# A change to a kernel

A Trainium2 kernel in raw Bass. Each change is traced through the code before it is run; then its result is given, and at the end why.

## The inputs

The reference program's inputs, by name, type and shape:

~~~text
x: float32 [6250, 256]
src: int32 [106250]
dst: int32 [106250]
edge_attr_16: float32 [106250, 16]
edge_attr_4: float32 [106250, 4]
edge_attr_64: float32 [106250, 64]
L0_gnn_W_up0: float32 [64, 64]
L0_gnn_W_up1: float32 [64, 64]
L0_gnn_M1: float32 [16, 64]
L0_gnn_M2: float32 [64, 64]
L0_gnn_M3: float32 [64, 64]
L0_gnn_M4: float32 [64, 256]
L0_gnn_W_lin0: float32 [64, 64]
L0_gnn_W_lin1: float32 [64, 64]
L0_gnn_Wsc0: float32 [64, 64]
L0_gnn_Wsc1: float32 [64, 64]
L0_gnn_Wc0: float32 [64, 5]
L0_gnn_Wc1: float32 [64, 4]
L0_gnn_WB0: float32 [64, 64]
L0_gnn_WB1: float32 [64, 64]
L0_gnn_gamma0: float32 [64]
L0_gnn_beta0: float32 [64]
L0_gnn_gamma1: float32 [64]
L1_gnn_W_src: float32 [256, 256]
L1_gnn_gamma: float32 [256]
L1_gnn_beta: float32 [256]
L2_gnn_W: float32 [256, 256]
L2_gnn_W_e: float32 [64, 256]
L2_gnn_att_src: float32 [8, 32]
L2_gnn_att_dst: float32 [8, 32]
L2_gnn_att_edge: float32 [8, 32]
L2_gnn_bias: float32 [256]
L2_gnn_gamma: float32 [256]
L2_gnn_beta: float32 [256]
L3_gnn_W: float32 [256, 256]
L3_gnn_att_src: float32 [8, 32]
L3_gnn_att_dst: float32 [8, 32]
L3_gnn_bias: float32 [256]
L3_gnn_gamma: float32 [256]
L3_gnn_beta: float32 [256]
~~~

## The kernel

This version passes the check below. Parts that the changes do not touch are left out, as marked.

~~~python
from contextlib import ExitStack
import numpy as np
import concourse.bass as bass
from concourse import mybir
F32 = mybir.dt.float32
BF16 = mybir.dt.bfloat16
I32 = mybir.dt.int32
ALU = mybir.AluOpType
ACT = mybir.ActivationFunctionType
AX = mybir.AxisListType
DVE = mybir.EngineType.DVE
PE = mybir.EngineType.PE
ds = bass.ds
P = 128
# ... lines 15 to 21 left out
ST = ET + NT
Z = 7
SP_ = Z * P
C = 64
H, CH = 8, 32
HW = CH + 1
TW = H * HW
# ... lines 29 to 34 left out
U = 16
NB = ST // U
U2 = 8
NB2 = ST // U2
UC = 8
# ... lines 40 to 46 left out
        self.sem, self.base, self.n = sem, 0, 0
    def inc(self, ins, by=1):
# ... lines 49 to 105 left out
def later(i):
    return not isinstance(i, int) or i > 0
def reach(eng, sem, value):
    if not isinstance(value, int) or value > 0:
        eng.wait_ge(sem, value)
# ... lines 111 to 116 left out
class Projection:
    names = ["w", "fold", "st", "ag", "ep", "sq", "rc", "h", "tr", "ht", "mm", "o", "st0", "st1", "kp", "sum", "sc"]
    def __init__(self, nc, k, tag, s, es, outputs, width, split=False, att=None, self_score=False):
        self.nc, self.k, self.outputs, self.split, self.att, self.self_score = nc, k, outputs, split, att, self_score
        self.S = {n: s[tag + n] for n in self.names}
        def sb(name, shape):
            return es.enter_context(nc.sbuf_tensor(tag + name, shape, F32))
# ... lines 124 to 138 left out
        self.psT = es.enter_context(nc.psum_tensor(tag + "psT", [P, 2, 512], F32))
# ... lines 140 to 148 left out
        nc, S, b = self.nc, self.S, t % 2
# ... lines 150 to 162 left out
        nc, S, k, at = self.nc, self.S, self.k, slice(t * G, (t + 1) * G)
# ... lines 164 to 169 left out
        nc, S, k = self.nc, self.S, self.k
# ... lines 171 to 188 left out
    def copy(self, eng, n, scalar=False):
        eng.wait_ge(self.S["tr"], n + 1)
        reach(eng, self.S["mm"], n - 1)
        to, of = self.hT[:, n % 2, :, :].rearrange("p q c -> p (q c)"), self.psT[:, n % 2, 0:2 * P]
# ... lines 193 to 209 left out
        nc, S, t = self.nc, self.S, n // G
# ... lines 211 to 232 left out
        nc, S, w = self.nc, self.S, self.w
# ... lines 234 to 266 left out
def prepare(nc, k, load_weights):
# ... lines 268 to 272 left out
    with es:
        S = {n: s["prep_" + n] for n in names + soft}
        def sb(name, shape, dt=F32):
            return es.enter_context(nc.sbuf_tensor("prep_" + name, shape, dt))
# ... lines 277 to 295 left out
        tf = sb("tf", [P, Z])
# ... lines 297 to 304 left out
        use = sb("use", [P, Z])
# ... lines 306 to 316 left out
        by = sb("by", [NB, 5, U])
# ... lines 318 to 446 left out
        def _(pe):
            def turned():
# ... lines 449 to 464 left out
                nc.tensor.transpose(ps[2][:, 64:64 + NB], usew[:, :], k.ident[0:NB, 0:NB]).then_inc(S["tr"], 1)
# ... lines 466 to 481 left out
        def _(v):
# ... lines 483 to 555 left out
            nc.vector.tensor_copy(metaT[:, :], ps[1][0:4 * Z, 3 * P:4 * P]).then_inc(S["me"], 1)
# ... lines 557 to 587 left out
            nc.vector.tensor_copy(metaT2[:, :], ps[0][0:2 * Z, 0:P]).then_inc(S["me"], 1)
            project(SECOND, THIRD)
            K = U + 1
# ... lines 591 to 638 left out
def project(nc, k, tag, load_weights, weight_loads, outputs, width, split=False, att=None, self_score=False):
    names = ["w", "h", "tr", "ht", "mm", "o", "sum", "fold", "st0", "st1", "kp", "sc"]
    es, s = scope(nc, [tag + n for n in names])
    with es:
        S = {n: s[tag + n] for n in names}
        def sb(name, shape, dt=F32):
            return es.enter_context(nc.sbuf_tensor(tag + name, shape, dt))
# ... lines 646 to 656 left out
        psT = es.enter_context(nc.psum_tensor(tag + "psT", [P, 2, 512], F32))
# ... lines 658 to 710 left out
        def _(pe):
# ... lines 712 to 714 left out
            def turn(t, b):
# ... lines 716 to 719 left out
                ins.then_inc(S["tr"], 1)
            def multiply(t, b):
# ... lines 722 to 730 left out
                ins.then_inc(S["mm"], 1)
# ... lines 732 to 737 left out
        def _(v):
# ... lines 739 to 756 left out
            def copy(t, b):
                v.wait_ge(S["tr"], t + 1)
                reach(v, S["mm"], t - 1)
                nc.vector.tensor_copy(hT[:, b, :, :].rearrange("p q c -> p (q c)"),
                                      psT[:, b, 0:2 * P]).then_inc(S["ht"], 1)
# ... lines 762 to 769 left out
            if att:
                c = Count(S["sc"])
                def step(ins):
                    c.inc(ins)
                    v.wait_ge(c.sem, c.value())
# ... lines 775 to 785 left out
def aggregate(nc, k, tag, w_e, att_edge):
# ... lines 787 to 789 left out
    with es:
        S = {n: s[tag + n] for n in names + ["gat0", "gat1", "gat2", "gat3"]}
        def sb(name, shape, dt=F32):
            return es.enter_context(nc.sbuf_tensor(tag + name, shape, dt))
        def pt(name, shape):
            return es.enter_context(nc.psum_tensor(tag + name, shape, F32))
        W = D + 1
        RING = 6
        NF = (ET + EU - 1) // EU
        idx = [sb(f"idx{b}", [P, U2], I32) for b in range(4)]
        rows = [sb(f"rows{b}", [P, U2, W]) for b in range(4)]
        sel = [sb(f"sel{b}", [P, U2, P]) for b in range(4)]
# ... lines 802 to 808 left out
        psA = pt("psA", [P, RING, 512])
# ... lines 810 to 846 left out
        def _(g):
            def gather(t, c, i, left):
                b, n = c % 4, turns(c, i)
                g.wait_ge(i_sem[b], n * 16 + 16)
                if later(n):
                    g.wait_ge(S["mm"], (t - 3) * U2)
                g.sem_inc(S["go"], 1)
# ... lines 854 to 859 left out
        def _(pe):
            def turn(t, b, n):
                pe.wait_ge(f_sem[b], n * 16 + (32 if isinstance(t, int) and t == NF - 1 else 16))
# ... lines 863 to 871 left out
            def multiply(t, c, i, left):
# ... lines 873 to 875 left out
                pe.wait_ge(S["sel"], t + 1)
                pe.wait_ge(r_sem[b], n * per + per)
                for u in range(U2):
                    reach(pe, S["acc"], t * U2 + (u + 1 - RING))
                    nc.tensor.matmul(psA[:, (c * U2 + u) % RING, 0:W], sel[b][:, u, :], rows[b][:, u, :], start=True,
                                     stop=True).then_inc(S["mm"], 1)
# ... lines 882 to 887 left out
        def _(a):
            def leave(t, b, n):
                a.wait_ge(S["ft"], t + 1)
                reach(a, S["em"], t - 3)
                nc.scalar.activation(fT[:, b, :], psF[:, :], ACT.Copy).then_inc(S["fe"], 1)
# ... lines 893 to 901 left out
            def one_hot(t, b):
# ... lines 903 to 908 left out
                nc.scalar.activation(sel[b][:, :, :], sel[b][:, :, :], ACT.Relu, bias=k.ones[:, 0:1], scale=-1.0
                                     ).then_inc(S["sel"], 1)
# ... lines 911 to 923 left out
        def _(v):
            for b in range(4):
                nc.vector.memset(rows[b][:, :, D:], 1.0).then_inc(S["cl"], 1)
            nc.vector.memset(k.acc[:, :, :], 0.0).then_inc(S["cl"], 1)
# ... lines 928 to 937 left out
            def add(t, c, i, left):
                _, at = nc.values_load_multi_w_load_instructions(
                    k.node_tile[0:1, ds(t * U2, U2)], engines=[DVE], min_val=0, max_val=NT - 1,
                    skip_runtime_bounds_check_because="made in prepare() from counts of at most NT - 1")
                for u in range(U2):
                    v.wait_ge(S["mm"], t * U2 + (u + 1))
                    if u == 0 and isinstance(t, int) and t == 0:
                        v.wait_ge(S["cl"], 5)
                    else:
                        v.wait_ge(S["acc"], t * U2 + u)
                    to = wide(k.acc[:, ds(at[u], 1), :])
                    nc.vector.tensor_tensor(to, to, psA[:, (c * U2 + u) % RING, 0:W], ALU.add).then_inc(S["acc"], 1)
            eras(v, add)
            v.wait_ge(S["acc"], ST)
            nc.vector.tensor_copy(k.deg[:, :], k.acc[:, :, D]).then_inc(S["deg"], 1)
            v.wait_ge(S["deg"], 1)
def convolve(nc, k, tag):
# ... lines 955 to 960 left out
    with es:
        S = {n: s[tag + n] for n in names + gats}
        def sb(name, shape, dt=F32):
            return es.enter_context(nc.sbuf_tensor(tag + name, shape, dt))
        def pt(name, shape):
            return es.enter_context(nc.psum_tensor(tag + name, shape, F32))
# ... lines 967 to 969 left out
        rows = [sb(f"rows{b}", [P, 2, 4, D]) for b in range(2)]
        sel = [sb(f"sel{b}", [P, UC, P]) for b in range(2)]
# ... lines 972 to 983 left out
        psT = pt("psT", [P, 2, 2, 2, D])
        psA = pt("psA", [P, 2, 2, D])
# ... lines 986 to 1026 left out
        def _(g):
            for w in (m1, m2, m3):
                g.memset(w[:], 0.0).then_inc(S["wf"], 1)
            def gather(t, b, i):
                g.wait_ge(i_sem[b], i * 16 + 16)
                for m in range(2):
                    if later(i):
                        g.wait_ge(S["x"], t * 2 + (m - 3))
                    g.sem_inc(S["go"], 1)
# ... lines 1036 to 1041 left out
        def _(a):
            def stage(q, t, b):
# ... lines 1044 to 1049 left out
                to = (rT, r1, r2, r3)[q][b]
                nc.scalar.activation(to[:, :], psM[:, b, 0:P] if q == 0 else psM[:, b, :],
                                     ACT.Copy if q == 0 else ACT.Silu).then_inc(S[("rx", "a1", "a2", "a3")[q]], 1)
            def spread(t, b, i, m):
                if m == 0:
                    a.wait_ge(ls_sem[b], i * 16 + 16)
                a.wait_ge(g_sem[b][m], i * 64 + 64)
                reach(a, S["msg"], t * 2 + (m - 1))
                for n in range(4):
                    row = rows[b][:, m, place(n), :].rearrange("p (k c) -> p k c", c=C)
                    for x in range(3):
                        ins = nc.scalar.activation(z[:, m, place(n), 1 + x:5 + x:3, :], row[:, 0:2 + x:1 + x, :],
                                                   ACT.Copy, scale=sh[b][:, 4 * m + n, 1 + x:2 + x])
                ins.then_inc(S["z"], 1)
            def scale(t, b, i, m):
                if m == 0:
                    a.wait_ge(S["sel"], t + 1)
# ... lines 1067 to 1100 left out
        def _(pe):
# ... lines 1102 to 1108 left out
            def layer(q, t, b):
                before, out = (("rx", "m1"), ("a1", "m2"), ("a2", "m3"))[q - 1]
                pe.wait_ge(S[before], t + 1)
# ... lines 1112 to 1119 left out
            def last_layer(t, b, m):
# ... lines 1121 to 1123 left out
                for q in range(2):
                    for u in range(2):
                        half = slice(u * C, u * C + C)
# ... lines 1127 to 1129 left out
            def multiply(t, b, m):
                pe.wait_ge(S["msg"], t * 2 + (m + 1))
                pe.wait_ge(S["sk"], t * 2 + (m + 1))
                for q in range(2):
# ... lines 1134 to 1143 left out
                    ins.then_inc(S["mm"], 1)
# ... lines 1145 to 1172 left out
        def _(v):
            nc.vector.memset(k.acc[:, :, 0:D], 0.0).then_inc(S["cl"], 1)
# ... lines 1175 to 1177 left out
            def select(t, b, i):
                reach(v, S["sk"], (t - 1) * 2)
                reach(v, S["mm"], (t - 1) * 4)
                nc.vector.tensor_tensor(sel[b][:, :, :], k.iota[:, :].unsqueeze(1).broadcast_to([P, UC, P]),
                                        k.dst_in[:, ds(t * UC, UC)].unsqueeze(2).broadcast_to([P, UC, P]),
                                        ALU.is_equal).then_inc(S["sel"], 1)
            def products(t, b, i, m):
# ... lines 1185 to 1201 left out
                nc.vector.tensor_tensor(pr[:, 1, :, 0, :], tp[:, :, 3, :], zs[:, :, 0, :], ALU.mult).then_inc(S["msg"], 1)
            def tiles_of(at, n):
                return nc.values_load_multi_w_load_instructions(
                    k.node_tile[0:1, ds(at, n)], engines=[DVE], min_val=0, max_val=NT - 1,
                    skip_runtime_bounds_check_because="made in prepare() from counts of at most NT - 1")[1]
            def add(t, m, at):
                for q in range(2):
                    v.wait_ge(S["mm"], t * 4 + (2 * m + q + 1))
                    for u in range(2):
                        if isinstance(t, int) and t + m + q + u == 0:
                            v.wait_ge(S["cl"], 1)
                        else:
                            v.wait_ge(S["acc"], t * UC + (4 * m + 2 * q + u))
                        to = wide(k.acc[:, ds(at[2 * q + u], 1), 0:D])
                        nc.vector.tensor_tensor(to, to, psA[:, q, u, :], ALU.add).then_inc(S["acc"], 1)
            select(0, 0, 0)
            def body(t, b, i):
                first = isinstance(t, int) and t == 0
# ... lines 1220 to 1229 left out
            v.wait_ge(S["acc"], ST)
def contract(nc, k, tag):
    names = ["w", "skip0", "skip1", "tr", "at", "lin", "a", "sq", "c", "b", "out", "o"]
    es, s = scope(nc, [tag + n for n in names])
    with es:
        S = {n: s[tag + n] for n in names}
        def sb(name, shape):
            return es.enter_context(nc.sbuf_tensor(tag + name, shape, F32))
        def pt(name, shape):
            return es.enter_context(nc.psum_tensor(tag + name, shape, F32))
# ... lines 1240 to 1246 left out
        A = sb("A", [P, 2, 4, 512])
# ... lines 1248 to 1252 left out
        psT = pt("psT", [P, 2, 512])
# ... lines 1254 to 1280 left out
        def _(pe):
            pe.wait_ge(S["w"], 16 * 12)
            def turn(g, h):
# ... lines 1284 to 1288 left out
                ins.then_inc(S["tr"], 1)
# ... lines 1290 to 1319 left out
        def _(a):
            def leave(g, h):
                a.wait_ge(S["tr"], 2 * g + h + 1)
# ... lines 1323 to 1327 left out
            def mapped(g):
                a.wait_ge(S["lin"], 2 * g + len(halves(g)))
                reach(a, S["b"], g - 1)
                rows, cols = shape(g)
# ... lines 1332 to 1342 left out
        def _(v):
            v.wait_ge(S["w"], 16 * 12)
            chain = Count(S["c"])
            def step(ins):
                chain.inc(ins)
                v.wait_ge(chain.sem, chain.value())
            def stt(out, in0, scalar, in1, op0, op1):
                return nc.vector.scalar_tensor_tensor(out=out, in0=in0, scalar=scalar, in1=in1, op0=op0, op1=op1)
            def polynomials(g):
                rows, cols = shape(g)
                b = g % 2
                a0, w, p0, p1 = A[rows, b, 0, cols], vv[rows, cols], q0[rows, cols], q1[rows, cols]
                def of(c, n):
# ... lines 1356 to 1372 left out
                stt(B[rows, b, 0, cols], w, of(c0, 2), p0, ALU.mult, ALU.add).then_inc(S["b"], 1)
# ... lines 1374 to 1392 left out
def batch_norm(nc, k, tag, gammas, betas, vectors):
# ... lines 1394 to 1397 left out
    with es:
        S = {n: s[tag + n] for n in names}
        if not vectors:
            S |= {f"g{b}": s[f"{tag}g{b}"] for b in range(2)}
        def sb(name, shape):
            return es.enter_context(nc.sbuf_tensor(tag + name, shape, F32))
# ... lines 1404 to 1463 left out
        def _(pe):
            def total(t, b, i, more):
                if not vectors:
                    pe.wait_ge(S["y"], t + 1)
                first = t == 0
                for g in range(G):
                    n = LN if t * G + g == NT - 1 else P
                    ins = nc.tensor.matmul(ps[:, 0, 0:D], k.ones[0:n, :], row(t * G + g)[0:n, :], start=first and g == 0,
                                           stop=not more and g == G - 1)
# ... lines 1473 to 1475 left out
            def total2(t, b, i, more):
                pe.wait_ge(S["sq"], t + 1)
                first = t == 0
                for g in range(G):
                    n = LN if t * G + g == NT - 1 else P
                    ins = nc.tensor.matmul(ps[:, 1, 0:D], k.ones[0:n, :], sq[0:n, b, g, :], start=first and g == 0,
                                           stop=not more and g == G - 1)
# ... lines 1483 to 1486 left out
        def _(v):
# ... lines 1488 to 1510 left out
            def center(t, b, i):
                out = k.acc[:, t * G:(t + 1) * G, 0:wd]
# ... lines 1513 to 1516 left out
            if vectors:
# ... lines 1518 to 1521 left out
                nc.vector.tensor_scalar(scale[:, C:D].rearrange("p (x c) -> p x c", x=3),
                                        std[:, 0:C].unsqueeze(1).broadcast_to([P, 3, C]),
# ... lines 1524 to 1547 left out
                    nc.vector.scalar_tensor_tensor(out=x, in0=tt[:, b], scalar=0.0, in1=x, op0=ALU.max,
                                                   op1=ALU.add).then_inc(S["x"], 1)
            for t in range(NG + 1):
                if t < NG:
                    apply(t, t % 2, t // 2)
                if t >= 1:
                    residual(t - 1, (t - 1) % 2, (t - 1) // 2)
# ... lines 1555 to 1568 stand in the diff
            return es.enter_context(nc.psum_tensor(tag + name, shape, F32))
        idx = [sb(f"idx{b}", [P, U], I32) for b in range(3)]
        rows = [sb(f"rows{b}", [P, U, RW]) for b in range(3)]
        bc = sb("bc", [P, U * P], BF16)
        ln = [sb(f"ln{b}", [HU, LW], BF16) for b in range(3)]
        LU = LW if own else LW - P
        hd = [sb(f"hd{b}", [1, HD]) for b in range(3)]
        ae = [sb(f"ae{b}", [HU, P]) for b in range(3)] if edge else None
        oneT = sb("oneT", [P, U * P], BF16)
        sel = sb("sel", [P, U, P])
        z = sb("z", [P, H, U])
        zz = sb("zz", [HU, P])
        sc = sb("sc", [HU, P])
        fwd = sb("fwd", [HU, P])
        loc = sb("loc", [HU, P])
        m1 = sb("m1", [HU, P])
        mx = sb("mx", [HU, P])
        df = sb("df", [HU, P])
        tf = sb("tf", [1, H, K])
        tb = sb("tb", [1, H, K])
        of = sb("of", [1, H, K])
        ob = sb("ob", [1, H, K])
        inc = sb("inc", [1, 2, HU])
        cin = sb("cin", [HU, 2])
        arg = sb("arg", [1, H])
        al = sb("al", [1, H])
        minus = sb("minus", [1, H])
        if own:
# ... lines 1597 to 1609 stand in the diff
                if later(i):
                    sp.wait_ge(gas[b], i * full)
                sp.dma_start(idx[b][:, :], k.src_of[:, ds(t * U, U)]).then_inc(ix[b], 16)
                reach(sp, S["oh"], t)
                sp.dma_start(bc[:, :], k.dst_rows[ds(t * U, U)].rearrange("t e -> (t e)").partition_broadcast(P)
                             ).then_inc(S["bc"], 16)
                if later(i):
                    sp.wait_ge(S["d"], t - 2)
                sp.dma_start(ln[b][:, 0:LU], k.lines[ds(t * U, U), 0:LU].unsqueeze(0).broadcast_to([H, U, LU])
                             ).then_inc(lns[b], 16)
                if edge:
# ... lines 1621 to 1627 stand in the diff
        def _(g):
# ... lines 1629 to 1636 stand in the diff
                                         ).then_inc(gas[b], 16)
            triples(g, NB, gather)
        @block.tensor
        def _(pe):
            def spread(t, b, i):
                _, at = nc.values_load_multi_w_load_instructions(
                    k.node_of[0:1, ds(t * K, U)], engines=[PE], min_val=0, max_val=NT - 1,
                    skip_runtime_bounds_check_because="made in prepare() from counts of at most NT - 1")
                pe.wait_ge(S["oh"], t + 1)
                reach(pe, S["z"], t)
# ... lines 1647 to 1676 stand in the diff
                pe.wait_ge(S["al"], t + 1)
# ... lines 1678 to 1717 stand in the diff
                ins.then_inc(S["c"], 1)
                a.wait_ge(S["c"], t * 2 + (half + 1))
                part = sel[:, u0:u0 + U // 2, :]
                nc.scalar.activation(part, part, ACT.Relu, bias=k.ones[:, 0:1], scale=-1.0).then_inc(S["sel"], 1)
            def body(t, b, i):
                if not (isinstance(t, int) and t == 0):
# ... lines 1724 to 1731 stand in the diff
                nc.scalar.activation(inc[0:1, 0, :].rearrange("o (h u) -> o h u", h=H), of[0:1, :, 0:U], ACT.Copy)
# ... lines 1733 to 1751 stand in the diff
        @block.vector
        def _(v):
            for t_, c_ in ((tb, LOW), (of, LOW), (minus, -1.0), (tf, LOW), (ob, LOW)):
                nc.vector.memset(t_[:, :] if t_ is minus else t_[:, :, :], c_).then_inc(S["init"], 1)
            nc.vector.memset(k.acc[:, :, :], 0.0).then_inc(S["init"], 1)
# ... lines 1757 to 1768 stand in the diff
                nc.vector.tensor_tensor(z[:, :, :], a_src, part[:, 0], ALU.add).then_inc(S["v"], 1)
                v.wait_ge(S["v"], t * 9 + 1)
                nc.vector.tensor_tensor(z[:, :, :], z[:, :, :], part[:, 1], ALU.add).then_inc(S["v"], 1)
                v.wait_ge(S["v"], t * 9 + 2)
                nc.vector.tensor_tensor(z[:, :, :], z[:, :, :], part[:, 2], ALU.add).then_inc(S["z"], 1)
            def within(t, b, i):
                v.wait_ge(S["zt"], t + 1)
                v.wait_ge(lns[b], i * 16 + 16)
                reach(v, S["tb"], t)
# ... lines 1778 to 1787 stand in the diff
                v.wait_ge(S["v"], t * 9 + 4)
                nc.vector.tensor_tensor_scan(fwd[:, :], ln[b][:, pen], sc[:, :], LOW, ALU.add, ALU.max
                                             ).then_inc(S["v"], 1)
                v.wait_ge(S["v"], t * 9 + 5)
                nc.vector.tensor_tensor_scan(loc[:, ::-1], ln[b][:, nextp][:, ::-1], fwd[:, ::-1], LOW, ALU.add, ALU.max
                                             ).then_inc(S["loc"], 1)
            def between(t, b, i):
                nc.vector.tensor_copy(tf[0:1, :, 0], of[0:1, :, U]).then_inc(S["v"], 1)
                v.wait_ge(hds[b], i * 16 + 16)
                v.wait_ge(S["tr"], t + 1)
                v.wait_ge(S["v"], t * 9 + 6)
                reach(v, S["cp"], t)
                def line(t_):
                    return t_[0:1, :, :].rearrange("o h u -> o (h u)")
                nc.vector.tensor_tensor_scan(line(ob)[:, ::-1], hd[b][0:1, H * K:2 * H * K][:, ::-1], line(tb)[:, ::-1],
                                             LOW, ALU.add, ALU.max).then_inc(S["v"], 1)
                nc.vector.tensor_tensor_scan(line(of), hd[b][0:1, 0:H * K], line(tf), LOW, ALU.add, ALU.max
                                             ).then_inc(S["lev"], 1)
                v.wait_ge(S["v"], t * 9 + 7)
                reach(v, S["al"], t)
                nc.vector.tensor_tensor(arg[0:1, :], tf[0:1, :, 0], ob[0:1, :, 0], ALU.subtract).then_inc(S["v"], 1)
                v.wait_ge(S["v"], t * 9 + 8)
                nc.vector.tensor_scalar(arg[0:1, :], arg[0:1, :], 0.0, hd[b][0:1, HD - 1:HD], ALU.min, ALU.mult
                                        ).then_inc(S["arg"], 1)
# ... lines 1812 to 1818 stand in the diff
                nc.vector.scalar_tensor_tensor(out=mx[:, :], in0=ln[b][:, suf], scalar=cin[:, 1:2], in1=m1[:, :],
                                               op0=ALU.add, op1=ALU.max).then_inc(S["mx"], 1)
                v.wait_ge(S["mx"], t + 1)
                if own:
                    nc.vector.tensor_tensor(me[:, :], ln[b][:, last], mx[:, :], ALU.mult)
# ... lines 1824 to 1850 stand in the diff
                    k.node_of[0:1, ds(t * K, K)], engines=[DVE], min_val=0, max_val=NT - 1,
                    skip_runtime_bounds_check_because="made in prepare() from counts of at most NT - 1")[1]
            def body(t, b, i):
                first = isinstance(t, int) and t == 0
                if first:
                    transpose_hot(0, 0, 0)
# ... lines 1857 to 1882 stand in the diff
    es, s = scope(nc, [tag + n for n in names])
    with es:
        S = {n: s[tag + n] for n in names}
        def sb(name, shape):
            return es.enter_context(nc.sbuf_tensor(tag + name, shape, F32))
        AWD = TW + (H if own else 0)
        NK = (G + 1) // 2
# ... lines 1890 to 1908 left out
        psY = es.enter_context(nc.psum_tensor(tag + "psY", [P, 2, NK, 2, D], F32))
        block = es.enter_context(nc.Block())
        sums = k.acc[:, :, 0:TW].rearrange("p n (h c) -> p n h c", c=HW)
        def group(t):
            return slice(t * G, (t + 1) * G)
        def spread(per_node, t):
            return per_node[:, group(t), :].unsqueeze(3).broadcast_to([P, G, H, CH])
        def by_head(t):
            return t.rearrange("p g (h c) -> p g h c", c=CH)
        def each(row):
            return row[:, :].unsqueeze(1).broadcast_to([P, G, D])
        @block.sync
        def _(sp):
            for n in range(2):
                sp.dma_start(bias_row[0:1, n, :], bias.unsqueeze(0)).then_inc(S["row"], 16)
# ... lines 1924 to 1939 left out
        def _(pe):
            pe.wait_ge(S["row"], 64)
            for t in range(NG):
# ... lines 1943 to 1945 left out
                for n in range(NK):
                    two = slice(2 * n, min(2 * n + 2, G))
                    w = two.stop - two.start
                    to = psY[:, t % 2, n, 0:w, :].rearrange("p g d -> p (g d)")
                    nc.tensor.matmul(to, k.ident[:, :], wide(m[:, t % 2, two, :]), start=True, stop=False)
                    nc.tensor.matmul(to, k.ident[:, :], wide(h[:, t % 2, two, :]), start=False, stop=False)
                    nc.tensor.matmul(to, k.ones[0:1, :], wide(bias_row[0:1, 0:w, :]), start=False, stop=True
                                     ).then_inc(S["y"], 1)
        @block.scalar
        def _(a):
            if own:
                a.wait_ge(S["d"], 5)
                nc.scalar.activation(ex[:, :, :, :], ex[:, :, :, :], ACT.Exp).then_inc(S["ex"], 1)
# ... lines 1959 to 1979 left out
        def _(v):
            if own:
                den = sums[:, :, :, CH]
                c = Count(S["d"])
                def step(ins):
                    c.inc(ins)
                    v.wait_ge(c.sem, c.value())
                step(nc.vector.tensor_scalar(alone[:, :], k.deg[:, :], 0.5, LOW, ALU.is_lt, ALU.mult))
                step(nc.vector.tensor_tensor(last[:, :, :], k.acc[:, :, TW:AWD], alone[:, :].unsqueeze(2).broadcast_to(
# ... lines 1989 to 1996 left out
                step(nc.vector.tensor_tensor(ex[:, :], ex[:, :], rden[:, :, :].unsqueeze(1).broadcast_to([P, 2, NT, H]),
                                             ALU.mult))
                factor = ex[:, 0]
            else:
                nc.vector.tensor_scalar(rden[:, :, :], sums[:, :, :, CH], 1e-16, None, ALU.add).then_inc(S["d"], 1)
# ... lines 2002 to 2004 left out
                factor = rden
            v.wait_ge(S["row"], 64)
            def mean(t):
                reach(v, S["y"], (t - 1) * NK)
                if own:
                    v.wait_ge(S[f"ld{t % 2}"], 16 * (t // 2 + 1))
                    nc.vector.tensor_tensor(by_head(h[:, t % 2]), mine[:, t % 2].rearrange(
                        "p g (h c) -> p g h c", c=HW)[:, :, :, 0:CH], spread(ex[:, 1], t), ALU.mult).then_inc(S["h"], 1)
                nc.vector.tensor_tensor(by_head(m[:, t % 2]), sums[:, group(t), :, 0:CH], spread(factor, t), ALU.mult
# ... lines 2014 to 2053 left out
def build(nc, ins, out):
# ... lines 2055 to 2074 left out
    with ExitStack() as es:
        def sb(name, shape, dt=F32):
            return es.enter_context(nc.sbuf_tensor(name, shape, dt))
# ... lines 2078 to 2085 left out
        k.ident = sb("ident", [P, P])
        k.ones = sb("ones", [P, P])
# ... lines 2088 to 2094 left out
        def weights0(sp, w, sem):
            for q in range(2):
                for o, n in ((0, 0 if q == 0 else 1), (1, 1)):
                    for m, name in enumerate(("W_up", "Wsc")):
                        sp.dma_start(w[o * C:(o + 1) * C, q, m * 128 + o * C:m * 128 + (o + 1) * C],
                                     w0[f"{name}{n}"]).then_inc(sem, 16)
# ... lines 2101 to 2107 left out
        def plain(sp, w, sem):
            for q in range(2):
                sp.dma_start(w[:, q, 0:D], ins["L1_gnn_W_src"][q * P:(q + 1) * P, :]).then_inc(sem, 16)
        def by_heads(name):
            def load(sp, w, sem):
                for q in range(2):
                    sp.dma_start(w[:, q, 0:TW].rearrange("p (h c) -> p h c", c=HW)[:, :, 0:CH],
                                 ins[name][q * P:(q + 1) * P, :].rearrange("p (h c) -> p h c", c=CH)).then_inc(sem, 16)
# ... lines 2116 to 2141 left out
~~~

## The check

Each version is built for the chip and then run in the instruction-level simulator with its race detector on. The run must end, and the outputs must be finite and agree with the reference within bounds. A version can fail by a data race, a semaphore race, a deadlock, NaN or inf, wrong values, a read of memory that it has not written, or a refusal by the build. The simulator fills memory that was never written with NaN and refuses most reads of bytes that still belong to an earlier tile.

## Change 1, to the kernel above

~~~diff
--- before.py
+++ after.py
@@ -1555,14 +1555,16 @@
             v.wait_ge(S["x"], NG)
 def gat(nc, k, tag, edge, own):
     names = ["ix0", "ix1", "ix2", "ln0", "ln1", "ln2", "hd0", "hd1", "hd2", "ae0", "ae1", "ae2", "bc",
-             "init", "oh", "sp", "z", "zt", "loc", "tb", "tr", "lev", "arg", "cc", "cp", "cs", "al", "A", "rs", "d", "dt", "w",
-             "msg", "sel", "mm", "acc", "c", "v", "mx", "go"]
+             "init", "oh", "z", "zt", "loc", "tb", "tr", "lev", "arg", "cc", "cp", "cs", "al", "rs", "d", "dt", "w",
+             "msg", "sel", "acc", "c", "v", "mx", "go"]
     es, s = scope(nc, [tag + n for n in names], [(tag + f"ga{b}", k.gathered.pop()) for b in range(3)])
     with es:
         S = {n: s[tag + n] for n in names + ["ga0", "ga1", "ga2"]}
         RW = TW + (H if own else 0)
         K = U + 1
         HU = H * U
+        Q = U // 4
+        HALF = RW // 2
         def sb(name, shape, dt=F32):
             return es.enter_context(nc.sbuf_tensor(tag + name, shape, dt))
         def pt(name, shape):
@@ -1597,13 +1599,18 @@
             me = sb("me", [HU, P])
         psE = pt("psE", [P, 512])
         psT = pt("psT", [HU, 512])
-        psC = pt("psC", [P, 512])
-        psA = pt("psA", [P, 4, 512])
+        psA = pt("psA", [P, 2, 3, 512])
         block = es.enter_context(nc.Block())
         ix, lns, hds, aes, gas = ([S[n + str(b)] for b in range(3)] for n in ("ix", "ln", "hd", "ae", "ga"))
+        quarter = [(S["zt"], 2), (S["tb"], 2), (S["cc"], 2), (S["dt"], 3)]
+        turned, others, ends_, starts = slice(0, P), slice(P, 2 * P), slice(2 * P, 3 * P), slice(0, P)
+        factor, brought = slice(3 * P, 3 * P + H), slice(3 * P + H, 3 * P + H + 2)
         full = 16 * U
         pen, pref, suf = slice(0, P), slice(P + 1, 2 * P + 1), slice(2 * P + 1, 3 * P + 1)
         nextp, last = slice(1, P + 1), slice(3 * P + 1, LW)
+        def summed(eng, t, q):
+            sem, more = quarter[q]
+            reach(eng, sem, t + more)
         @block.sync
         def _(sp):
             def load(t, b, i):
@@ -1621,7 +1628,7 @@
                     sp.dma_start(ae[b][:, :], k.edge_steps[ds(t * U, U), :].rearrange("u (h e) -> h u e", h=H)
                                  ).then_inc(aes[b], 16)
                 if later(i):
-                    sp.wait_ge(S["A"], t - 2)
+                    sp.wait_ge(S["dt"], t - 1)
                 sp.dma_start(hd[b][:, :], k.heads[ds(t, 1), :]).then_inc(hds[b], 16)
             triples(sp, NB, load)
         @block.gpsimd
@@ -1629,8 +1636,8 @@
             def gather(t, b, i):
                 g.wait_ge(ix[b], i * 16 + 16)
                 for u in range(U):
-                    if later(i) and u % 4 == 0:
-                        g.wait_ge(S["mm"], t * U + (u + 4 - 3 * U))
+                    if later(i) and u % Q == 0:
+                        summed(g, t - 3, u // Q)
                         g.sem_inc(S["go"], 1)
                     g.indirect_dma_start(rows[b][:, u, 0:TW], None, k.sender_rows,
                                          bass.IndirectOffsetOnAxis(ap=idx[b][:, u:u + 1], axis=0)
@@ -1647,30 +1654,37 @@
                 for u in range(U):
                     ins = nc.tensor.matmul(psE[:, u * 3 * H:(u + 1) * 3 * H], oneT[:, u * P:(u + 1) * P],
                                            wide(k.recv[:, ds(at[u], 1), :]), start=True, stop=True)
-                ins.then_inc(S["sp"], 1)
-            def sums(t, b, steps):
-                for u in steps:
-                    if u % (U // 2) == 0:
-                        half = u // (U // 2)
-                        pe.wait_ge(S["msg"], t * 2 + (half + 1))
-                        pe.wait_ge(S["sel"], t * 2 + (half + 1))
-                    reach(pe, S["acc"], t * U + (u - 3))
-                    nc.tensor.matmul(psA[:, u % 4, 0:RW], sel[:, u, :], rows[b][:, u, :], start=True,
-                                     stop=True).then_inc(S["mm"], 1)
+                return ins
+            def sums(t, b, q):
+                half = q // 2
+                if q % 2 == 0:
+                    pe.wait_ge(S["msg"], t * 2 + (half + 1))
+                    pe.wait_ge(S["sel"], t * 2 + (half + 1))
+                reach(pe, S["acc"], t * U + Q * (q - 1))
+                to = psA[:, q % 2]
+                for n in range(Q):
+                    u = q * Q + n
+                    if n == 3:
+                        ins = nc.tensor.matmul(to[:, 2, 0:RW], sel[:, u, :], rows[b][:, u, :], start=True, stop=True)
+                        continue
+                    for o in range(2):
+                        ins = nc.tensor.matmul(to[:, o, n * HALF:(n + 1) * HALF], sel[:, u, :],
+                                               rows[b][:, u, o * HALF:(o + 1) * HALF], start=True, stop=True)
+                return ins
             def turn(t):
                 pe.wait_ge(S["z"], t + 1)
                 reach(pe, S["msg"], t * 2)
-                nc.tensor.transpose(psT[:, 0:P], z[:, :, :].rearrange("p h u -> p (h u)"), k.ident[:, :]
+                reach(pe, S["rs"], t)
+                nc.tensor.transpose(psT[:, turned], z[:, :, :].rearrange("p h u -> p (h u)"), k.ident[:, :]
                                     ).then_inc(S["zt"], 1)
             def edges_of(t):
                 pe.wait_ge(S["loc"], t + 1)
-                reach(pe, S["rs"], t)
-                nc.tensor.transpose(psC[0:1, 0:HU], loc[:, P - 1:P], k.ident[:, :])
-                nc.tensor.transpose(psC[0:1, HU:2 * HU], loc[:, 0:1], k.ident[:, :]).then_inc(S["tb"], 1)
+                nc.tensor.transpose(psT[0:1, ends_], loc[:, P - 1:P], k.ident[:, :])
+                nc.tensor.transpose(psT[0:1, starts], loc[:, 0:1], k.ident[:, :]).then_inc(S["tb"], 1)
             def columns(t, b, i):
                 pe.wait_ge(S["cp"], t + 1)
                 for a in range(2):
-                    ins = nc.tensor.matmul(psC[0:HU, 2 * HU + a:2 * HU + a + 1], inc[0:1, a, :], k.ones[0:1, 0:1],
+                    ins = nc.tensor.matmul(psT[0:HU, brought][:, a:a + 1], inc[0:1, a, :], k.ones[0:1, 0:1],
                                            start=True, stop=True)
                 ins.then_inc(S["cc"], 1)
             def factors(t, b, i):
@@ -1678,40 +1692,42 @@
                 pe.wait_ge(S["cs"], t + 1)
                 pe.wait_ge(hds[b], i * 16 + 16)
                 at = hd[b][0:1, 2 * H * K:2 * H * K + P]
-                nc.tensor.matmul(psC[:, 3 * P:3 * P + H], at, al[0:1, :], start=True, stop=False)
-                nc.tensor.matmul(psC[:, 3 * P:3 * P + H], at, minus[0:1, :], start=False, stop=True).then_inc(S["A"], 1)
+                nc.tensor.matmul(psT[:, factor], at, al[0:1, :], start=True, stop=False)
+                nc.tensor.matmul(psT[:, factor], at, minus[0:1, :], start=False, stop=True)
             def back(t):
                 pe.wait_ge(S["d"], t + 1)
                 if own:
-                    nc.tensor.transpose(psT[:, 2 * P:3 * P], me[:, :], k.ident[:, :])
-                nc.tensor.transpose(psT[:, P:2 * P], df[:, :], k.ident[:, :]).then_inc(S["dt"], 1)
+                    nc.tensor.transpose(psT[:, others], me[:, :], k.ident[:, :])
+                nc.tensor.transpose(psT[:, turned], df[:, :], k.ident[:, :]).then_inc(S["dt"], 1)
             def body(t, b, i):
                 before = (b - 1) % 3
                 first = isinstance(t, int) and t == 0
-                spread(t, b, i)
                 if not first:
-                    sums(t - 1, before, range(0, 3))
+                    sums(t - 1, before, 0)
                 turn(t)
                 if not first:
-                    sums(t - 1, before, range(3, 7))
+                    sums(t - 1, before, 1)
                 edges_of(t)
                 if not first:
-                    sums(t - 1, before, range(7, 11))
+                    sums(t - 1, before, 2)
                 columns(t, b, i)
                 if not first:
-                    sums(t - 1, before, range(11, 15))
+                    sums(t - 1, before, 3)
+                if not (isinstance(t, int) and t == NB - 1):
+                    spread(t + 1, (b + 1) % 3, i + (b + 1) // 3)
+                factors(t, b, i)
                 back(t)
-                factors(t, b, i)
-                if not first:
-                    sums(t - 1, before, range(15, 16))
             pe.wait_ge(S["init"], 6)
+            spread(0, 0, 0).then_inc(S["dt"], 1)
             triples(pe, NB, body)
-            sums(NB - 1, (NB - 1) % 3, range(U))
+            for q in range(4):
+                sums(NB - 1, (NB - 1) % 3, q).then_inc(quarter[q][0], 1)
         @block.scalar
         def _(a):
             def one_hot(t, half):
                 u0 = half * (U // 2)
-                reach(a, S["mm"], t * U + (u0 + U // 2 - U))
+                if not (isinstance(t, int) and t == 0):
+                    summed(a, t - 1, half * 2 + 1)
                 for u in range(u0, u0 + U // 2):
                     ins = nc.scalar.activation(sel[:, u, :], k.iota[:, :], ACT.Abs, bias=k.dst_in[:, ds(t * U + u, 1)],
                                                scale=-1.0)
@@ -1724,8 +1740,8 @@
                     one_hot(t - 1, 1)
                 a.wait_ge(S["tb"], t + 1)
                 reach(a, S["lev"], t)
-                nc.scalar.activation(tf[0:1, :, 1:K], psC[0:1, 0:HU].rearrange("o (h u) -> o h u", h=H), ACT.Copy)
-                nc.scalar.activation(tb[0:1, :, 0:U], psC[0:1, HU:2 * HU].rearrange("o (h u) -> o h u", h=H), ACT.Copy
+                nc.scalar.activation(tf[0:1, :, 1:K], psT[0:1, ends_].rearrange("o (h u) -> o h u", h=H), ACT.Copy)
+                nc.scalar.activation(tb[0:1, :, 0:U], psT[0:1, starts].rearrange("o (h u) -> o h u", h=H), ACT.Copy
                                      ).then_inc(S["tr"], 1)
                 a.wait_ge(S["lev"], t + 1)
                 reach(a, S["cc"], t)
@@ -1733,19 +1749,18 @@
                 nc.scalar.activation(inc[0:1, 1, :].rearrange("o (h u) -> o h u", h=H), ob[0:1, :, 1:K], ACT.Copy
                                      ).then_inc(S["cp"], 1)
                 a.wait_ge(S["arg"], t + 1)
-                reach(a, S["A"], t)
+                reach(a, S["dt"], t + 1)
                 nc.scalar.activation(al[:, :], arg[:, :], ACT.Exp).then_inc(S["al"], 1)
                 a.wait_ge(S["cc"], t + 1)
                 reach(a, S["d"], t)
-                nc.scalar.activation(cin[:, :], psC[0:HU, 2 * HU:2 * HU + 2], ACT.Copy).then_inc(S["cs"], 1)
-                a.wait_ge(S["dt"], t + 1)
+                nc.scalar.activation(cin[:, :], psT[0:HU, brought], ACT.Copy).then_inc(S["cs"], 1)
+                a.wait_ge(S["dt"], t + 2)
                 by = rows[b][:, :, 0:TW].rearrange("p u (h c) -> p h u c", c=HW)[:, :, :, CH]
                 if own:
                     nc.scalar.activation(rows[b][:, :, TW:RW].rearrange("p u h -> p h u"),
-                                         psT[:, 2 * P:3 * P].rearrange("p (h u) -> p h u", h=H), ACT.Copy)
-                nc.scalar.activation(psT[:, 3 * P:4 * P], psT[:, P:2 * P], ACT.Exp)
-                nc.scalar.activation(by, psT[:, P:2 * P].rearrange("p (h u) -> p h u", h=H), ACT.Exp
-                                     ).then_inc(S["w"], 1)
+                                         psT[:, others].rearrange("p (h u) -> p h u", h=H), ACT.Copy)
+                nc.scalar.activation(by, psT[:, turned].rearrange("p (h u) -> p h u", h=H), ACT.Exp)
+                nc.scalar.activation(psT[:, turned], psT[:, turned], ACT.Exp).then_inc(S["w"], 1)
                 one_hot(t, 0)
             triples(a, NB, body)
             one_hot(NB - 1, 1)
@@ -1757,12 +1772,12 @@
             v.wait_ge(S["init"], 6)
             def transpose_hot(t, b, i):
                 v.wait_ge(S["bc"], t * 16 + 16)
-                reach(v, S["sp"], t)
+                reach(v, S["dt"], t)
                 nc.vector.tensor_scalar(oneT[:, :], bc[:, :], k.lane[:, 0:1], None, ALU.is_equal
                                         ).then_inc(S["oh"], 1)
             def score(t, b, i):
                 v.wait_ge(gas[b], i * full + full)
-                v.wait_ge(S["sp"], t + 1)
+                v.wait_ge(S["dt"], t + 1)
                 reach(v, S["zt"], t)
                 a_src = rows[b][:, :, 0:TW].rearrange("p u (h c) -> p h u c", c=HW)[:, :, :, CH]
                 part = psE[:, 0:U * 3 * H].rearrange("p (u q h) -> p q h u", q=3, h=H)
@@ -1778,10 +1793,10 @@
                 useless = k.mask[:, ds(t, 1)]
                 if edge:
                     v.wait_ge(aes[b], i * 16 + 16)
-                    nc.vector.scalar_tensor_tensor(out=zz[:, :], in0=psT[:, 0:P], scalar=useless, in1=ae[b][:, :],
+                    nc.vector.scalar_tensor_tensor(out=zz[:, :], in0=psT[:, turned], scalar=useless, in1=ae[b][:, :],
                                                    op0=ALU.add, op1=ALU.add).then_inc(S["v"], 1)
                 else:
-                    nc.vector.tensor_scalar(zz[:, :], psT[:, 0:P], useless, None, ALU.add).then_inc(S["v"], 1)
+                    nc.vector.tensor_scalar(zz[:, :], psT[:, turned], useless, None, ALU.add).then_inc(S["v"], 1)
                 v.wait_ge(S["v"], t * 9 + 3)
                 nc.vector.scalar_tensor_tensor(out=sc[:, :], in0=zz[:, :], scalar=0.2, in1=zz[:, :], op0=ALU.mult,
                                                op1=ALU.max).then_inc(S["v"], 1)
@@ -1812,7 +1827,7 @@
                 v.wait_ge(S["lev"], t + 1)
             def differ(t, b, i):
                 v.wait_ge(S["cs"], t + 1)
-                reach(v, S["dt"], t)
+                reach(v, S["dt"], t + 1)
                 nc.vector.scalar_tensor_tensor(out=m1[:, :], in0=ln[b][:, pref], scalar=cin[:, 0:1], in1=loc[:, :],
                                                op0=ALU.add, op1=ALU.max).then_inc(S["v"], 1)
                 v.wait_ge(S["v"], t * 9 + 9)
@@ -1824,27 +1839,33 @@
                 nc.vector.tensor_tensor(df[:, :], sc[:, :], mx[:, :], ALU.subtract).then_inc(S["d"], 1)
             def weigh(t, b, i):
                 v.wait_ge(S["w"], t + 1)
-                weight = psT[:, 3 * P:4 * P].rearrange("p (h u) -> p u h", h=H)
+                weight = psT[:, turned].rearrange("p (h u) -> p u h", h=H)
                 for half in range(2):
                     u = slice(half * (U // 2), (half + 1) * (U // 2))
                     r = rows[b][:, u, 0:TW].rearrange("p u (h c) -> p u h c", c=HW)
                     nc.vector.tensor_tensor(r[:, :, :, 0:CH], r[:, :, :, 0:CH],
                                             weight[:, u, :].unsqueeze(3).broadcast_to([P, U // 2, H, CH]), ALU.mult
                                             ).then_inc(S["msg"], 1)
-            def add(t, at, steps):
-                for u in steps:
-                    v.wait_ge(S["mm"], t * U + (u + 1))
+            def add(t, at, q):
+                summed(v, t, q)
+                of = psA[:, q % 2]
+                for n in range(Q):
+                    u = q * Q + n
                     if u:
                         v.wait_ge(S["acc"], t * U + u)
                     else:
                         v.wait_ge(S["rs"], t + 1)
                     to = wide(k.acc[:, ds(at[u], 1), :])
-                    nc.vector.tensor_tensor(to, to, psA[:, u % 4, 0:RW], ALU.add).then_inc(S["acc"], 1)
+                    if n == 3:
+                        nc.vector.tensor_tensor(to, to, of[:, 2, 0:RW], ALU.add).then_inc(S["acc"], 1)
+                    else:
+                        to = to.rearrange("p (o d) -> p o d", o=2)
+                        nc.vector.tensor_tensor(to, to, of[:, 0:2, n * HALF:(n + 1) * HALF], ALU.add).then_inc(S["acc"], 1)
             def rescale(t, at):
-                v.wait_ge(S["A"], t + 1)
+                v.wait_ge(S["dt"], t + 2)
                 v.wait_ge(S["acc"], t * U)
                 to = wide(k.acc[:, ds(at[U], 1), 0:TW]).rearrange("p (h c) -> p h c", c=HW)
-                nc.vector.scalar_tensor_tensor(out=to, in0=psC[:, 3 * P:3 * P + H].unsqueeze(2).broadcast_to([P, H, HW]),
+                nc.vector.scalar_tensor_tensor(out=to, in0=psT[:, factor].unsqueeze(2).broadcast_to([P, H, HW]),
                                                scalar=1.0, in1=to, op0=ALU.add, op1=ALU.mult).then_inc(S["rs"], 1)
             def tiles_of(t):
                 return nc.values_load_multi_w_load_instructions(
@@ -1857,26 +1878,26 @@
                 else:
                     at = tiles_of(t - 1)
                 score(t, b, i)
-                if not first:
-                    add(t - 1, at, range(0, 3))
+                if not (isinstance(t, int) and t == NB - 1):
+                    transpose_hot(t + 1, (b + 1) % 3, i + (b + 1) // 3)
                 within(t, b, i)
                 if not first:
-                    add(t - 1, at, range(3, 7))
+                    add(t - 1, at, 0)
                 between(t, b, i)
                 if not first:
-                    add(t - 1, at, range(7, 11))
+                    add(t - 1, at, 1)
                 differ(t, b, i)
-                if not first:
-                    add(t - 1, at, range(11, U))
-                if not (isinstance(t, int) and t == NB - 1):
-                    transpose_hot(t + 1, (b + 1) % 3, i + (b + 1) // 3)
                 if first:
                     v.sem_inc(S["rs"], 1)
                 else:
+                    add(t - 1, at, 2)
+                    add(t - 1, at, 3)
                     rescale(t, at)
                 weigh(t, b, i)
             triples(v, NB, body)
-            add(NB - 1, tiles_of(NB - 1), range(U))
+            at = tiles_of(NB - 1)
+            for q in range(4):
+                add(NB - 1, at, q)
             v.wait_ge(S["acc"], ST)
 def attend(nc, k, tag, bias, gamma, beta, own, out=None):
     names = ["row", "ld0", "ld1", "h", "d", "ex", "t", "y", "sa", "ag", "ep", "sq", "sh", "n", "u", "x", "s0", "s1", "ag2", "gm"]
~~~

### Trace

1. Hunks in order.
- Names: "sp", "A", "mm" go; `Q = U // 4` = 4; `HALF = RW // 2` = 132, or 136 with own.
- PSUM: `psC` goes, `psA` becomes [P,2,3,512]; `quarter`, the slices of `psT` and `summed` are new.
- SP: the `hd` load waits on "dt".
- GpSimd: the gather waits through `summed`.
- PE: `spread` returns its last matmul; `sums` works by quarter; `turn` waits on "rs"; edges, columns and factors write `psT`; `factors` precedes `back`; `spread(t+1)` is issued one trip ahead.
- ACT: `one_hot` uses `summed`; reads move to `psT`; the two Exps swap and one is in place.
- DVE: waits move to "dt"; `transpose_hot(t+1)` moves before `within`; `add` goes by quarter; `rescale` reads `psT`.

2. PSUM space. `psE` 1 bank, `psT` 1, `psA` 2*3 = 6: 8 banks of 8. Columns in `to[:, o, n * HALF:(n + 1) * HALF]` end at 3*136 = 408 for n = 2, and n = 3 takes bank 2, 0:272. Every output stays in a bank.

3. Does each quarter have a faithful signal? "zt": `turn(t)` raises it to t+1, after `sums(t-1, .., 0)` in PE order; `summed(t-1, 0)` asks for (t-1)+2 = t+1. "tb" and "cc" likewise follow quarters 1 and 2. "dt": `spread(0, 0, 0).then_inc` gives 1, `back(t)` gives t+2; quarter 3 of t-1 asks for (t-1)+3 = t+2. The Trainium skill's TensorE page says matmuls complete in program order, so the later increment covers the earlier ones. At the end "zt" goes from NB to NB+1 = (NB-1)+2, and "dt" from NB+1 to NB+2 = (NB-1)+3. All match.

4. Reuse of `psA`. `reach(pe, S["acc"], t * U + Q * (q - 1))`: q=0, t=1 asks 12, so quarter 2 of tile 0 has left slot 0. q=1 asks 16, quarter 3 has left slot 1. q=2 asks 20, quarter 0 of tile 1. q=3 asks 24. Each equals the last reader of that slot. For t=0, q=0 and q=1 ask -4 and 0, skipped.

5. Does `add` match the layout? `to.rearrange("p (o d) -> p o d", o=2)` gives halves of 132 or 136, and `of[:, 0:2, n * HALF:...]` holds the same halves in banks 0 and 1. n=3 reads 0:RW of bank 2. One PSUM input, SBUF output: legal. "acc" still rises once per u, so waits at t*16+u hold.

6. Old "sp" waits. `score(t)` asks dt >= t+1: t=0 gets the opening 1; t=5 gets 6 from `back(4)`, issued after `spread(5)`. `transpose_hot(t+1)` asks t+1, meaning `spread(t)` has read `oneT`. `spread(t+1)` waits oh >= t+2 and z >= t+1, so `psE` has been read by `score(t)`. Closed.

7. Old "A" waits. `hd` for tile t reuses tile t-3: dt >= t-1 is `back(t-3)`, after `factors(t-3)`. `al` asks t+1, which is `back(t-1)`, after `factors(t-1)`. `differ` asks t+1, so `df` and `me` were read by `back(t-1)`. All exact.

8. Gather into `rows[b]` for t=3, q=3: dt >= 3, which is `back(1)` (1+2), issued after `sums(0, .., 3)`. q=0: zt >= 2, `turn(1)`. Sound. `one_hot(t, 0)` asks tb >= t+1, so quarters 0 and 1 of t-1 have read the low half of `sel`; half 1 asks dt >= t+2, `back(t)`, issued after quarter 3.

9. Cycle at t=1? DVE: score(1), transpose_hot(2), within(1), add(0,0), between(1), add(0,1), differ(1), add(0,2), add(0,3), rescale(1), weigh(1). PE: sums q0 (msg, sel 1, acc skipped), turn(1) needs z=2, msg=2, rs>=1; the DVE `sem_inc` gives rs 1. sums q1; edges_of needs loc 2, after zt 2. add(0,0) needs zt 2. sums q2 needs acc 4 and sel 2; `one_hot(0, 1)` skips its wait. columns needs cp 2 after between(1). sums q3 needs acc 8, from add(0,1), which needs tb 2. spread(2) needs oh 3; the bc load for tile 2 needs oh 2. factors needs al and cs; back needs d 2. add(0,2) needs cc 2, add(0,3) needs dt 3. rescale needs dt 3 and acc 16. Nothing closes a loop; the last trip only skips `spread` and `transpose_hot`.

10. Bytes in `psT`: turned and starts 0:128, others 128:256, ends_ 256:384, factor 384:392, brought 392:394. Does `starts` destroy scores still wanted? `edges_of` waits loc >= t+1, and loc follows the read into `zz`. `back` rewrites 0:128 after d, which follows cs, which follows the ACT copies of the edges. `turn(t+1)` waits msg >= 2(t+1) and rs >= t+1, so `weigh` and `rescale` have read their parts.

11. Accumulation: the pair in `factors` (start then no start) has no matmul into `psT` between its halves, so no bits are cleared midway.

12. The swapped Exps: the first reads turned into `by`, the second rewrites turned in place and raises "w". This is write after read on ACT, with no wait between the two; DVE waits on "w". PE reads `by` only after msg, which follows "w".

13. Bank sharing in `psT`. PE accesses are fenced by steps 10 and by cs before `factors`. After dt = t+2, however, ACT reads and rewrites turned while DVE `rescale` reads factor in the same bank. Is there an order? `rescale` waits dt >= t+2 and acc >= 16t, neither raised by ACT after its psT work. No semaphore orders them. The PSUM page says even reads by two engines in one bank and quadrant collide. The bytes are disjoint (384:392 against 0:256). In time, `add(t-1, at, 3)` also waits for dt >= t+2 and then runs four chained adds of 264 or 272 elements: by the VectorE cost formula, about 4*(120+264)/0.96 = 1600 ns. ACT's two or three calls on 128 columns take about (172+128)/1.2 = 250 ns each, 750 ns. ACT leaves the bank before `rescale` enters, by time only.

14. Weighing. Values, counts, space and progress all close. The riskiest access is `rescale` reading `psT[:, factor]` beside the ACT Exps: bytes disjoint, time separated by the four adds ahead of it, but no semaphore. A detector that judged banks by semaphore order alone would report it. The forecast is a pass, with that bank conflict as the chief doubt.

Verdict before the run: it passes the check (chance of passing: 66 in 100).

### Result

The version failed with a data race.

~~~text
PsumBankConflict: PSUM bank conflict (core 0): DVE READ(g2psT) and the earlier Activation WRITE(g2psT) both use PSUM bank 1, partitions 0-31, and nothing orders them: the earlier instruction is Activation instruction #5969 and engine DVE is only synchronized with Activation instructions through #5967.
Prior Instruction I-17679 : ACT Activation out=[dt.float32@g2psT_set:[[512, 128], [1, 128]]] in=[dt.float32@g2psT_set:[[512, 128], [1, 128]], 0, 1, 0] func=ActivationFunctionType.Exp  update:S[g2w]++1
Current Instruction I-18496 : DVE TensorScalarPtr out=[dt.float32@acc2_set:R[DVE_tmp_18494][[12936, 128], [1, 264]]] in=[dt.float32@g2psT_set+384:[[512, 128], [1, 8], [0, 33]], 1, dt.float32@acc2_set:R[DVE_tmp_18494][[12936, 128], [1, 264]]] op0=AluOpType.add reverse0=False op1=AluOpType.mult reverse1=False apply_transpose=False is_tensor_scalar_addr=False is_scalar_tensor_tensor=True is_tensor_tensor_scan=False negate_second_output=False  update:S[g2rs]++1
~~~

## Trying a fix

Step 13 found this pair: instruction #5969 is the in-place Exp that raises "w", and I-18496 is `rescale` reading `g2psT_set+384`. DVE is ordered with ACT only through #5967. `rescale` must wait for "w" at t+1; four adds ahead of it are no order.

~~~diff
--- before.py
+++ after.py
@@ -1864,4 +1864,5 @@
             def rescale(t, at):
                 v.wait_ge(S["dt"], t + 2)
+                v.wait_ge(S["w"], t + 1)
                 v.wait_ge(S["acc"], t * U)
                 to = wide(k.acc[:, ds(at[U], 1), 0:TW]).rearrange("p (h c) -> p h c", c=HW)
~~~

"w" rises after every ACT access to `psT` in trip t, so both Exps precede the factor read. ACT reaches "w" through "cs", "d" and "dt", none of which needs `rescale(t)`, so no cycle arises; `weigh` already waits for the same count. No memory or count changes. The other `psT` pairs of ACT and DVE are ordered by "tb", "cs", "msg", "rs" and "w". A second fault hidden by the first is the remaining risk. Chance of passing: 88 in 100.

The patched version passed the check.

The pass confirms that ordering `rescale` after "w" at t+1 removes the reported conflict, and it showed no second fault; the patched version was not run on a chip. The patch cures the fault. It gives up any overlap of `rescale` with ACT's last `psT` calls and leaves the "dt" wait redundant. It already was, since `add(t - 1, at, 3)` ahead of `rescale` waits for t+2, and ACT now covers it too through "w". Moving `weigh`'s "w" wait ahead of `rescale` would also do, if trip 0, which runs no `rescale`, keeps it; that was not run.

## Why change 1 failed

The deciding rule, on the Trainium skill's PSUM page, is that two engines on one bank and quadrant need ordering, whatever the columns. Before the change the factor lay in `psC` and the Exps in `psT`, so separate banks protected the read. On a chip, overlap raises an error and damages data. The four adds probably keep the two apart, so harm is unclear; not run.

The trace in hindsight. Step 13 wrote "No semaphore orders them", then closed the pair with "ACT leaves the bank before `rescale` enters, by time only". It let estimated durations stand in for an order. The stated check runs the simulator with its race detector on and fails a version for a data race, and the step had already shown that neither `dt` nor `acc` comes from ACT after its `psT` work. That was enough to forecast a failure.

Step 14 said that a detector working by semaphore order alone would report the pair, yet it kept the bank conflict only as "the chief doubt" instead of treating it as the deciding test. Its "Values, counts, space and progress all close" is no answer to an unordered bank pair.

The 1600 ns and 750 ns of step 13 follow from the formulas cited. They bear on how likely a collision is on a chip, not on the check. Step 10 fenced PE's accesses to the bank but left ACT against DVE to step 13. The patched version passed with one wait added.

To carry over. When a change merges two PSUM banks into one, check every pair of accesses by two engines that now meets there in one 32-partition quadrant for a semaphore path from one access to the other. Disjoint columns or an estimated time gap do not supply that order.
